# A change to a kernel

A Trainium2 kernel in raw Bass. Each change is traced through the code before it is run; then its result is given, and at the end why.

## The inputs

From the reference program:

~~~python
kernel_name = 'mk_seq_preln_d1_jaxref_r8_93ebb0'
_drawn_inputs = setup_inputs
def setup_inputs(seed: int=0):
    np.random.seed(seed)
    _w = jnp.asarray
    def _L0_attn_setup():
        import jax, jax.numpy as jnp
        import numpy as np
        from jax import lax
        N_EMBD = 128
        N_HEAD = 16
        HEAD_DIM = N_EMBD // N_HEAD
        EPS = 1e-06
        B, T = (4, 256)
        def _feature_map(x):
            return jax.nn.elu(x) + 1.0
        key = jax.random.key(seed)
        ks = jax.random.split(key, 5)
        scale = 1.0 / np.sqrt(N_EMBD)
        return {'x': jax.random.normal(ks[0], (B, T, N_EMBD), jnp.float32), 'W_attn': jax.random.normal(ks[1], (N_EMBD, 3 * N_EMBD), jnp.float32) * scale, 'b_attn': jax.random.normal(ks[2], (3 * N_EMBD,), jnp.float32) * 0.01, 'W_proj': jax.random.normal(ks[3], (N_EMBD, N_EMBD), jnp.float32) * scale, 'b_proj': jax.random.normal(ks[4], (N_EMBD,), jnp.float32) * 0.01}
    _L0_attn_in = _L0_attn_setup()
    def _L0_ffn_setup():
        import jax, jax.numpy as jnp
        import numpy as np
        B, S, D = (4, 256, 128)
        EXP = 4
        H = EXP * D
        E = 8
        TOP_K = 2
        key = jax.random.key(seed)
        ks = jax.random.split(key, 8)
        scale1 = 1.0 / np.sqrt(D)
        scale2 = 1.0 / np.sqrt(H)
        x = jax.random.normal(ks[0], (B, S, D), dtype=jnp.float32)
        W1 = jax.random.uniform(ks[1], (E, D, H), jnp.float32, -scale1, scale1)
        b1 = jax.random.uniform(ks[2], (E, H), jnp.float32, -scale1, scale1)
        W2 = jax.random.uniform(ks[3], (E, H, D), jnp.float32, -scale2, scale2)
        b2 = jax.random.uniform(ks[4], (E, D), jnp.float32, -scale2, scale2)
        Wr = jax.random.uniform(ks[5], (D, E), jnp.float32, -scale1, scale1)
        br = jax.random.uniform(ks[6], (E,), jnp.float32, -scale1, scale1)
        return {'input_emb': x, 'W1': W1, 'b1': b1, 'W2': W2, 'b2': b2, 'Wr': Wr, 'br': br}
    _L0_ffn_in = _L0_ffn_setup()
    _d = {'L0_attn_x': _L0_attn_in['x'], 'L0_attn_W_attn': _L0_attn_in['W_attn'], 'L0_attn_b_attn': _L0_attn_in['b_attn'], 'L0_attn_W_proj': _L0_attn_in['W_proj'], 'L0_attn_b_proj': _L0_attn_in['b_proj'], 'L0_ffn_W1': _L0_ffn_in['W1'], 'L0_ffn_b1': _L0_ffn_in['b1'], 'L0_ffn_W2': _L0_ffn_in['W2'], 'L0_ffn_b2': _L0_ffn_in['b2'], 'L0_ffn_Wr': _L0_ffn_in['Wr'], 'L0_ffn_br': _L0_ffn_in['br']}
    _x0 = _d['L0_attn_x']
    _d['L0_attn_x'] = jax.random.normal(jax.random.fold_in(jax.random.key(seed), 1), (16, 256, 128), dtype=_x0.dtype)
    del _x0
    return _d
def setup_inputs(seed=0):
    import zlib
    import numpy as np
    out = dict(_drawn_inputs(seed))
    spreads = {}
    factors = {'L0_attn_b_attn': 3.594, 'L0_attn_b_proj': 3.761, 'L0_ffn_b1': 3.826, 'L0_ffn_b2': 3.225}
    for name, (base, spread) in spreads.items():
        noise = np.random.default_rng([zlib.crc32(name.encode()), seed]).standard_normal(out[name].shape)
        drawn = base * np.exp(spread * noise) if base else spread * noise
        out[name] = jnp.asarray(drawn.astype(out[name].dtype))
    for name, factor in factors.items():
        out[name] = (out[name] * factor).astype(out[name].dtype)
    return out
~~~

## The kernel

This version passes the check below. Parts that the changes do not touch are left out, as marked.

~~~python
from contextlib import ExitStack
import concourse.bass as bass
from concourse import mybir
F32 = mybir.dt.float32
F16 = mybir.dt.float16
BF16 = mybir.dt.bfloat16
I32 = mybir.dt.int32
ALU = mybir.AluOpType
ACT = mybir.ActivationFunctionType
AX = mybir.AxisListType
def block_kernel(nc, x_d, wqkv_d, bqkv_d, wproj_d, bproj_d, w1_d, b1_d, w2_d, b2_d, wr_d, br_d, out_d):
    P = 128
    SEQS, T, D = x_d.shape
    NT = SEQS * T // P
    U = SEQS
    TPU = T // P
    H, DH = 16, D // 16
    E, _, HID = w1_d.shape
    HC = HID // P
    DV = DH + 1
    KV = DV * DH
    LN_EPS, DEN_EPS = 1e-5, 1e-6
    LOADS = 4
# ... lines 24 to 37 stand in the diff
        def sem(name):
            return ctx.enter_context(nc.semaphore(name))
        ps = ctx.enter_context(nc.psum_tensor("ps", [P, 8, 512], F32))
        x = sb("x", [P, NT, D])
        wqkv = sb("wqkv", [P, 3 * D])
        bqkv = sb("bqkv", [P, 3 * D])
        wproj = sb("wproj", [P, D])
# ... lines 45 to 47 left out
        w1h = sb("w1h", [P, E, HID], F16)
        w1l = sb("w1l", [P, E, HID], F16)
        w2h = sb("w2h", [P, E, HC, D], F16)
        w2l = sb("w2l", [P, E, HC, D], F16)
# ... lines 52 to 54 left out
        b1s = sb("b1s", [P, E * HC])
        b2p = sb("b2p", [3, E, D], BF16)
        ones3 = sb("ones3", [3, P], BF16)
        ident = sb("ident", [P, P])
# ... lines 59 to 62 left out
        iota = sb("iota", [P, E])
# ... lines 64 to 66 left out
        xn_s = sb("xn_s", [P, 2, TPU, D])
        xT_s = sb("xT_s", [P, 2, T])
        work = sb("work", [P, 2 * H * KV])
        qk = sb("qk", [P, NT, 2 * D])
        vaug = sb("vaug", [P, NT, H, DV])
        kv_s = sb("kv_s", [P, 2, TPU, H, KV])
# ... lines 73 to 102 stand in the diff
        stats_done = sem("stats_done")
        rstd_done = sem("rstd_done")
# ... lines 105 to 123 left out
        x2_done = sem("x2_done")
        var2_done = sem("var2_done")
# ... lines 126 to 138 stand in the diff
        wmax_done = sem("wmax_done")
        wall_done = sem("wall_done")
        scale_done = sem("scale_done")
        whi_done = sem("whi_done")
# ... lines 143 to 156 stand in the diff
                    body(it * 2 + par, par)
        def tiles(t, u):
            return t[:, bass.ds(u * TPU, TPU)]
        @block.sync
        def _(sp):
            for g in range(LOADS):
                sp.dma_start(x[:, g * TPL:(g + 1) * TPL, :], xv[:, g * TPL:(g + 1) * TPL, :]).then_inc(x_in[g], 16)
            sp.dma_start(wf[:, 0, :].rearrange("p (e h) -> p e h", e=E), w1_d.rearrange("e d h -> d e h")).then_inc(w1_in, 16)
            sp.dma_start(wf[:, 1, :].rearrange("p (e c d) -> p e c d", e=E, c=HC),
                         w2_d.rearrange("e (c p) d -> p e c d", p=P)).then_inc(w2_in, 16)
            sp.wait_ge(pfx_done, NT + 2 * TPU)
            sp.dma_start(b2r, b2_d.rearrange("e d -> (e d)").unsqueeze(0)).then_inc(small_in[6], 16)
# ... lines 169 to 178 stand in the diff
            nc.gpsimd.memset(ones[:], 1.0).then_inc(pchain, 1)
            nc.gpsimd.memset(ones3[:], 1.0).then_inc(const_done, 1)
            nc.gpsimd.memset(neghalf[:], -0.5).then_inc(const_done, 1)
            nc.gpsimd.memset(vaug[:, :, :, DH:DV], 1.0).then_inc(const_done, 1)
            nc.gpsimd.iota(iota_i[:], [[1, E]], base=0, channel_multiplier=0).then_inc(pchain, 1)
            pool.wait_ge(pchain, 3)
            nc.gpsimd.affine_select(out=ident[:], in_=ident[:], compare_op=ALU.not_equal, fill=1.0, base=0,
                                    pattern=[[-1, P]], channel_multiplier=1).then_inc(const_done, 1)
# ... lines 187 to 192 stand in the diff
            def kv_products(u, par):
                pool.wait_ge(phi_done, u + 3)
                pool.wait_ge(pfx_done, u * 2 + 2)
                for a in range(TPU):
                    k = qk[:, bass.ds(u * TPU + a, 1), D:2 * D].rearrange("p a (h i) -> p (a h) i", i=DH)
                    v = vaug[:, bass.ds(u * TPU + a, 1), :, :].rearrange("p a h j -> p (a h) j")
                    nc.gpsimd.tensor_tensor(kv_s[:, par, a].rearrange("p h (j i) -> p h j i", j=DV),
                                            k.unsqueeze(2).broadcast_to([P, H, DV, DH]),
                                            v.unsqueeze(3).broadcast_to([P, H, DV, DH]), ALU.mult).then_inc(kv_done, 1)
            units(pool, kv_products, 0, U // 2)
            pool.wait_ge(wmax_done, 3)
            nc.gpsimd.partition_all_reduce(sc[:, 4:7], sc[:, 0:3], P, bass.bass_isa.ReduceOp.max).then_inc(wall_done, 1)
            units(pool, kv_products, U // 2, U)
            pool.wait_ge(small_in[1], 16)
            for g in range(LOADS):
                xg = x[:, g * TPL:(g + 1) * TPL, :]
# ... lines 209 to 214 stand in the diff
            act.dma_start(bqkv[:, :], bqkv_d.partition_broadcast(P)).then_inc(small_in[0], 16)
            act.dma_start(bproj[:, :], bproj_d.partition_broadcast(P)).then_inc(small_in[1], 16)
# ... lines 217 to 221 left out
            nc.scalar.activation(b1T[:, :], ps[:, 6, 0:E * HC], ACT.Copy).then_inc(b1T_out, 1)
# ... lines 223 to 245 left out
            nc.scalar.activation(b1s[:], b1T[:], ACT.Abs).then_inc(wabs_done, 1)
            act.wait_ge(scale_done, 1)
            nc.scalar.activation(w1h[:].rearrange("p e h -> p (e h)"), wf[:, 0], ACT.Copy, scale=sc[:, 12:13]).then_inc(whi_done, 1)
            nc.scalar.activation(w2h[:].rearrange("p e c d -> p (e c d)"), wf[:, 1], ACT.Copy, scale=sc[:, 13:14]).then_inc(whi_done, 1)
            nc.scalar.activation(b1s[:], b1T[:], ACT.Copy, scale=sc[:, 17:18]).then_inc(achain, 1)
            def copy_yT(u, par):
                act.wait_ge(yT_done, u + 1)
                act.wait_ge(proj_done, u + 1)
# ... lines 254 to 281 stand in the diff
            def link(ins):
                count["chain"] += 1
# ... lines 284 to 291 stand in the diff
                with dve.Fori(0, TPL // 4) as i:
                    for j in range(4):
                        t = i * 4 + (j + g * TPL)
                        nc.vector.bn_stats(st[:, bass.ds(t, 1), :].rearrange("p a s -> p (a s)"),
                                           x[:, bass.ds(t, 1), :].rearrange("p a d -> p (a d)")).then_inc(bn_done, 1)
            dve.wait_ge(bn_done, NT)
# ... lines 298 to 311 left out
            def norm(u, par, which, done):
                for a in range(TPU):
                    t = u * TPU + a
                    ins = nc.vector.tensor_scalar(xn_s[:, par, a], x[:, bass.ds(t, 1), :].rearrange("p a d -> p (a d)"),
# ... lines 316 to 350 left out
            def attend(u, par):
                for a in range(TPU):
# ... lines 353 to 356 left out
                    for g, (h0, h1) in enumerate(HEADS):
                        n = h1 - h0
                        ins = nc.vector.tensor_tensor(
# ... lines 360 to 363 left out
                for a in range(TPU):
                    t = u * TPU + a
                    dve.wait_ge(m_done, t + 3)
                    nc.vector.tensor_reduce(nd[:, bass.ds(t, 1), :].rearrange("p a n -> p (a n)"),
                                            m_s[:, a].rearrange("p (n i) -> p n i", i=DH), AX.X, ALU.add).then_inc(red_done, 1)
            dve.wait_ge(phi_done, U + 2)
            units(dve, attend, 0, U)
            dve.wait_ge(wall_done, 1)
            i32 = lambda a, b: sc[:, a:b].bitcast(I32)
# ... lines 373 to 387 stand in the diff
            ndv = nd[:, :, :].rearrange("p t (h j) -> p t h j", j=DV)
            link(nc.vector.tensor_scalar(rd[:, :, :], ndv[:, :, :, DH], DEN_EPS, None, ALU.add))
            link(nc.vector.reciprocal(rd[:, :, :], rd[:, :, :]))
            dve.wait_ge(xb_done, LOADS)
            def quotient(u, par):
                nc.vector.tensor_tensor(xn_s[:, par].rearrange("p a (h j) -> p a h j", j=DH),
# ... lines 394 to 423 left out
            nc.vector.tensor_tensor(b2hml[:, 2], b2f, b2hml[:, 1], ALU.subtract).then_inc(b2_done, 1)
            dve.wait_ge(b2_done, 1)
            dve.wait_ge(rstd_done, 2)
            norm(0, 0, 1, norm2_done)
            norm(1, 1, 1, norm2_done)
            dve.wait_ge(small_in[4], 16)
# ... lines 430 to 440 stand in the diff
                for par in range(2):
                    u = it * 2 + par
                    dve.wait_ge(lg_done, u + 3)
                    nc.vector.tensor_tensor(tiles(lg, u), ps[:, 6 + par, 0:TPU * E].rearrange("p (a e) -> p a e", a=TPU),
                                            br[:, :].unsqueeze(1).broadcast_to([P, TPU, E]), ALU.add).then_inc(lgs_done, 1)
            with dve.Fori(0, U // 2 - 1) as it:
# ... lines 447 to 449 left out
            over_e = lambda a: a.unsqueeze(2).broadcast_to([P, NT, E])
# ... lines 451 to 462 left out
            link(nc.vector.scalar_tensor_tensor(out=r8[:, 2], in0=r8[:, 1], scalar=-3.4e38, in1=r8[:, 2],
                                                op0=ALU.mult, op1=ALU.add))
            top(r8[:, 2], r1[:, 1, :], r1[:, 6, :], r8[:, 0], r8[:, 3])
            nc.vector.tensor_tensor(r1[:, 3, :], r1[:, 1, :], r1[:, 0, :], ALU.subtract).then_inc(gap_done, 1)
            dve.wait_ge(gexp_done, 1)
            link(nc.vector.tensor_scalar(r1[:, 2, :], r1[:, 4, :], 1.0, None, ALU.add))
# ... lines 469 to 503 stand in the diff
            pe.wait_ge(small_in[5], 16)
            nc.tensor.transpose(ps[:, 6, 0:E * HC], b1r[:, :], ident[0:E * HC, 0:E * HC]).then_inc(b1T_done, 1)
            def turn(bank, par, done):
                for a in range(TPU):
                    ins = nc.tensor.transpose(ps[:, bank, a * P:(a + 1) * P], xn_s[:, par, a], ident[:, :])
                ins.then_inc(done, 1)
# ... lines 510 to 515 left out
            def qkv(it, last):
                for par in range(2):
# ... lines 518 to 520 left out
                    for a in range(TPU):
                        ins = nc.tensor.matmul(ps[:, 2 + 2 * par + a, 0:3 * D], xT_s[:, par, a * P:(a + 1) * P], wqkv[:, :],
# ... lines 523 to 531 left out
            def prefix(u, par):
                for a in range(TPU):
                    pe.wait_ge(kv_done, u * TPU + (a + 1))
                    pe.wait_ge(m_done, u * TPU + (a + 1))
                    for g, (h0, h1) in enumerate(HEADS):
# ... lines 537 to 540 left out
                        ins = nc.tensor.matmul(o, tri[:, :], kv[a], start=(a == 0), stop=True)
# ... lines 542 to 549 left out
            def proj(it, last):
                for par in range(2):
# ... lines 552 to 554 left out
                    for a in range(TPU):
                        ins = nc.tensor.matmul(ps[:, 2 + par, a * P:(a + 1) * P], xT_s[:, par, a * P:(a + 1) * P], wproj[:, :],
# ... lines 557 to 570 left out
            def router(it, last):
                for par in range(2):
                    u = it * 2 + par
                    pe.wait_ge(x2T_out, u + 1)
                    pe.wait_ge(lgs_done, u + 1)
                    for a in range(TPU):
                        ins = nc.tensor.matmul(ps[:, 6 + par, a * E:(a + 1) * E], xT_s[:, par, a * P:(a + 1) * P], wr[:, :],
                                               start=True, stop=True)
# ... lines 579 to 619 stand in the diff
    import numpy as _np
    import concourse.bacc as _bacc
# ... lines 622 to 633 left out
~~~

## The check

Each version is built for the chip and then run in the instruction-level simulator with its race detector on. The run must end, and the outputs must be finite and agree with the reference within bounds. A version can fail by a data race, a semaphore race, a deadlock, NaN or inf, wrong values, a read of memory that it has not written, or a refusal by the build. The simulator fills memory that was never written with NaN and refuses most reads of bytes that still belong to an earlier tile.

## Change 1, to the kernel above

~~~diff
--- before.py
+++ after.py
@@ -24,14 +24,29 @@
     TPL = NT // LOADS
     assert TPU == 2 and D == P and U % 2 == 0
     HEADS = [(0, 6), (6, 11), (11, 16)]
-    X_SCALE = 2.0 ** 11
+    X_SCALE = 2.0 ** 4
     W_TOP = 2.0 ** 9
     H_TOP = 2.0 ** 14
-    TOK = 512
-    NB = NT * P // TOK
-    SUB = TOK // P
+    TOP = 2
+    RT = [18, NT - 18]
+    R = len(RT)
+    T0 = [sum(RT[:r]) for r in range(R)]
+    RB = [TOP * n + E - 1 for n in RT]
+    B0 = [sum(RB[:r]) for r in range(R)]
+    NBLK = sum(RB)
+    BODY = 6
+    ITERS = NBLK // BODY
+    MIX_FROM = RB[0] // BODY
+    MIX = RT[0] // (ITERS - MIX_FROM)
+    TAIL = 7
+    DEPTH = 3
+    MID = NT * P // 2
+    assert NBLK % BODY == 0 and MIX * (ITERS - MIX_FROM) == RT[0] and RT[1] % TAIL == 0
     xv = x_d.rearrange("s (a p) d -> p (s a) d", p=P)
     ov = out_d.rearrange("s (a p) d -> p (s a) d", p=P)
+    x2_rows = nc.dram_tensor("x2_rows", [NT * P, D], F32).ap()
+    y_rows = nc.dram_tensor("y_rows", [NBLK * P, D], F32).ap()
+    x2v = x2_rows.rearrange("(t p) c -> p t c", p=P)
     with ExitStack() as ctx:
         def sb(name, shape, dt=F32):
             return ctx.enter_context(nc.sbuf_tensor(name, shape, dt))
@@ -73,30 +88,75 @@
         nd = sb("nd", [P, NT, H * DV])
         rd = sb("rd", [P, NT, H])
         lg = sb("lg", [P, NT, E])
-        r8 = sb("r8", [P, 5, NT, E])
+        r8 = sb("r8", [P, 4, NT, E])
         r1 = sb("r1", [P, 8, NT])
-        routed = sb("routed", [P, NT, E])
+        ident_h = sb("ident_h", [P, P], F16)
+        ones_h = sb("ones_h", [P, P], F16)
+        before_h = sb("before_h", [P, P], F16)
+        count_i = sb("count_i", [P, P], I32)
+        slot_of = sb("slot_of", [P, P], F16)
+        block_of = sb("block_of", [P, NBLK], F16)
+        block_f = sb("block_f", [P, NBLK])
+        full_at = sb("full_at", [P, max(RT)])
+        token_of = sb("token_of", [P, NT], F16)
+        in_round = sb("in_round", [P, E, NT])
+        in_row = sb("in_row", [P, R, E])
         b2hml = sb("b2hml", [1, 3, E * D], BF16)
         sc = sb("sc", [P, 24])
         ndf = nd[:, :, :].rearrange("p t n -> p (t n)")
-        xTh = ndf[:, 0:NT * P // 2].bitcast(F16)
-        xTl = ndf[:, NT * P // 2:NT * P].bitcast(F16)
         kvf = kv_s[:, :, :, :, :].rearrange("p b a h n -> p (b a h n)")
         b2r, b2s, b2f = (kvf[0:1, n * E * D:(n + 1) * E * D] for n in range(3))
         te = work[:, 0:4 * T * 2].rearrange("p (w a t d) -> p w a t d", w=2, a=2, t=TPU)
         t_s, e_s = te[:, 0], te[:, 1]
         m_s = work[:, :].rearrange("p (a n) -> p a n", a=2)
-        h32 = qk[:, 0:16, :].rearrange("p (b c n) d -> p b c (n d)", b=2, c=HC)
-        hh = vaug[:, 0:15, :, :].rearrange("p t h d -> p (t h d)")[:, 0:2048].bitcast(F16).rearrange(
-            "p (b c n) -> p b c n", b=2, c=HC)
-        hl = vaug[:, 15:31, :, :].rearrange("p t h d -> p (t h d)")[:, 0:2048].bitcast(F16).rearrange(
-            "p (b c n) -> p b c n", b=2, c=HC)
+        def places(region):
+            at = [0]
+            def place(n, dt=F32):
+                words = n if dt in (F32, I32) else n // 2
+                at[0] += words
+                assert at[0] <= region.shape[1]
+                v = region[:, at[0] - words:at[0]]
+                return v if dt == F32 else v.bitcast(dt)
+            return place
+        in_qk = places(qk[:, :, :].rearrange("p t d -> p (t d)"))
+        x2_words = in_qk(2 * TPU * D)
+        x2row = x2_words.bitcast(F16).rearrange("p (b a c) -> p b a c", b=2, a=TPU)
+        slot_hot = in_qk(TOP * NT * P, F16).rearrange("p (c t s) -> p c t s", c=TOP, t=NT)
+        HB = RB[0] + 1
+        block_hot = in_qk(TOP * NT * HB, F16).rearrange("p (c t n) -> p c t n", c=TOP, t=NT)
+        block_eq = in_qk(TOP * NT * HB, F16).rearrange("p (c t n) -> p c t n", c=TOP, t=NT)
+        in_nd = places(ndf)
+        xg_words = in_nd(BODY * D)
+        xg = xg_words.bitcast(F16).rearrange("p (b c) -> p b c", b=BODY)
+        xgT = in_nd(DEPTH * 2 * P, F16).rearrange("p (b c) -> p b c", b=DEPTH)
+        pre = in_nd(DEPTH * HC * P).rearrange("p (b c n) -> p b c n", b=DEPTH, c=HC)
+        hh = in_nd(DEPTH * HC * P, F16).rearrange("p (b c n) -> p b c n", b=DEPTH, c=HC)
+        hl = in_nd(DEPTH * HC * P, F16).rearrange("p (b c n) -> p b c n", b=DEPTH, c=HC)
+        in_v = places(vaug[:, :, :, :].rearrange("p t h d -> p (t h d)"))
+        ysb = in_v(DEPTH * D).rearrange("p (b d) -> p b d", b=DEPTH)
+        yg = in_v(TAIL * TOP * D).rearrange("p (b c d) -> p b c d", b=TAIL, c=TOP)
+        ids = in_v(NBLK, I32)
+        ix = in_v(BODY, I32)
+        ixy = in_v(TAIL * TOP, I32).rearrange("p (b c) -> p b c", b=TAIL)
+        expert_i = in_v(NBLK, I32)
+        pos_i = in_v(NT * TOP, I32).rearrange("p (t c) -> p t c", c=TOP)
+        part_i = in_v(2 * NT * TOP, I32).rearrange("p (w t c) -> p w t c", w=2, c=TOP)
+        part_h = in_v(2 * NT * TOP, F16).rearrange("p (w t c) -> p w t c", w=2, c=TOP)
+        pos_f = in_v(NT * TOP).rearrange("p (t c) -> p t c", c=TOP)
+        picked = in_v(NT * E, F16).rearrange("p (t e) -> p t e", e=E)
+        tot, upto, ahead = (in_v(E * NT).rearrange("p (e t) -> p e t", e=E) for _ in range(3))
+        pos8 = in_v(NT * E).rearrange("p (t e) -> p t e", e=E)
+        cnt, nblk, ends, base = (in_v(R * E).rearrange("p (r e) -> p r e", r=R) for _ in range(4))
+        full = in_v(R * E * max(RT)).rearrange("p (r e j) -> p r e j", r=R, e=E)
+        slot_past = in_qk(RB[0] * E)
+        expert_f = in_qk(NBLK)
         x_in = [sem(f"x_in{g}") for g in range(LOADS)]
         wq_in = sem("wq_in")
         w1_in = sem("w1_in")
         w2_in = sem("w2_in")
         small_in = [sem(f"small_in{g}") for g in range(7)]
         const_done = sem("const_done")
+        table_done = sem("table_done")
         chain = sem("chain")
         pchain = sem("pchain")
         achain = sem("achain")
@@ -126,13 +186,10 @@
         norm2_done = sem("norm2_done")
         x2T_done = sem("x2T_done")
         x2T_out = sem("x2T_out")
-        xh_done = sem("xh_done")
-        xl_done = sem("xl_done")
         lg_done = sem("lg_done")
         lgs_done = sem("lgs_done")
         gap_done = sem("gap_done")
         gexp_done = sem("gexp_done")
-        routed_done = sem("routed_done")
         b1T_done = sem("b1T_done")
         b1T_out = sem("b1T_out")
         wabs_done = sem("wabs_done")
@@ -143,14 +200,37 @@
         wlo_done = sem("wlo_done")
         b2_done = sem("b2_done")
         b2_in = sem("b2_in")
+        out_done = sem("out_done")
+        xh_done = sem("xh_done")
+        xl_done = sem("xl_done")
+        x2_stored = [sem(f"x2_stored{b}") for b in range(2)]
+        picked_done = sem("picked_done")
+        count_done = sem("count_done")
+        part_done = sem("part_done")
+        slot_hot_done = sem("slot_hot_done")
+        block_eq_done = sem("block_eq_done")
+        block_hot_done = sem("block_hot_done")
+        inverse_done = sem("inverse_done")
+        ids_done = sem("ids_done")
+        expert_done = sem("expert_done")
+        ix_done = sem("ix_done")
+        ixy_done = sem("ixy_done")
+        gathered = [sem(f"gathered{b}") for b in range(BODY)]
+        turn_done = sem("turn_done")
+        turn_out = sem("turn_out")
         up_done = sem("up_done")
-        relu1_done = sem("relu1_done")
+        pre_done = sem("pre_done")
         hi_done = sem("hi_done")
         lo_done = sem("lo_done")
         down_done = sem("down_done")
-        acc_done = sem("acc_done")
-        out_done = sem("out_done")
+        y_out = sem("y_out")
+        y_stored = [sem(f"y_stored{b}") for b in range(DEPTH)]
+        y_gathered = [sem(f"y_gathered{b}") for b in range(TAIL)]
+        mix_half = sem("mix_half")
+        mix_done = sem("mix_done")
         block = ctx.enter_context(nc.Block())
+        def stored_before(n, b):
+            return len(range(b, n, DEPTH))
         def units(eng, body, first, end):
             with eng.Fori(first // 2, end // 2) as it:
                 for par in range(2):
@@ -169,10 +249,27 @@
             sp.wait_ge(b2_done, 1)
             for r in range(3):
                 sp.dma_start(b2p[r:r + 1, :, :].rearrange("p e d -> p (e d)"), b2hml[0:1, r, :]).then_inc(b2_in, 16)
-            for b in range(NB):
-                sp.wait_ge(acc_done, (b + 1) * E * SUB + 2 * SUB)
-                sp.dma_start(ov[:, b * SUB:(b + 1) * SUB, :], x[:, b * SUB:(b + 1) * SUB, :]).then_inc(out_done, 16)
-            sp.wait_ge(out_done, 16 * NB)
+            def store_x2(u, par):
+                sp.wait_ge(xl_done, u + 1)
+                sp.dma_start(x2v[:, bass.ds(u * TPU, TPU), :], x2_words.rearrange("p (b a d) -> p b a d", b=2, a=TPU)[:, par]).then_inc(x2_stored[par], 16)
+            units(sp, store_x2, 0, U)
+            def store_y(n, j):
+                sp.wait_ge(y_out, n + 3)
+                sp.dma_start(y_rows[bass.ds(n * P, P), :], ysb[:, j % DEPTH]).then_inc(y_stored[j % DEPTH], 16)
+            def store_out(t, n):
+                sp.wait_ge(mix_done, t + (n + TAIL))
+                sp.dma_start(ov[:, bass.ds(t, n), :], x[:, bass.ds(t, n), :]).then_inc(out_done, 16)
+            with sp.Fori(0, MIX_FROM) as it:
+                for j in range(BODY):
+                    store_y(it * BODY + j, j)
+            with sp.Fori(MIX_FROM, ITERS) as it:
+                for j in range(BODY):
+                    store_y(it * BODY + j, j)
+                store_out(it * MIX + (-MIX_FROM * MIX), MIX)
+            with sp.Fori(0, RT[1] // TAIL) as it:
+                for s in range(TAIL):
+                    store_out(it * TAIL + (T0[1] + s), 1)
+            sp.wait_ge(out_done, 16 * (ITERS - MIX_FROM + RT[1]))
         @block.gpsimd
         def _(pool):
             nc.gpsimd.memset(ident[:], 0.0).then_inc(pchain, 1)
@@ -187,6 +284,26 @@
             nc.gpsimd.affine_select(out=tri[:], in_=ones[:], compare_op=ALU.is_ge, fill=0.0, base=0,
                                     pattern=[[1, P]], channel_multiplier=-1).then_inc(const_done, 1)
             nc.gpsimd.tensor_copy(iota[:], iota_i[:]).then_inc(const_done, 1)
+            nc.gpsimd.memset(ones_h[:], 1.0).then_inc(table_done, 1)
+            nc.gpsimd.memset(in_round[:], 1.0).then_inc(table_done, 1)
+            nc.gpsimd.memset(in_row[:], 1.0).then_inc(table_done, 1)
+            nc.gpsimd.iota(count_i[:], [[1, P]], base=0, channel_multiplier=0).then_inc(table_done, 1)
+            pool.wait_ge(const_done, 6)
+            pool.wait_ge(table_done, 4)
+            nc.gpsimd.tensor_copy(ident_h[:], ident[:]).then_inc(table_done, 1)
+            nc.gpsimd.affine_select(out=before_h[:], in_=ones_h[:], compare_op=ALU.is_ge, fill=0.0, base=-1,
+                                    pattern=[[1, P]], channel_multiplier=-1).then_inc(table_done, 1)
+            for r in range(R):
+                nc.gpsimd.memset(in_round[:, :, T0[r]:T0[r] + 1], 0.0).then_inc(table_done, 1)
+            nc.gpsimd.memset(in_row[:, :, 0:1], 0.0).then_inc(table_done, 1)
+            nc.gpsimd.tensor_copy(slot_of[:], count_i[:]).then_inc(table_done, 1)
+            nc.gpsimd.tensor_copy(block_of[:], count_i[:, 0:NBLK]).then_inc(table_done, 1)
+            nc.gpsimd.tensor_copy(block_f[:], count_i[:, 0:NBLK]).then_inc(table_done, 1)
+            nc.gpsimd.tensor_scalar(full_at[:], count_i[:, 0:max(RT)], float(P), None, ALU.mult).then_inc(table_done, 1)
+            pool.wait_ge(table_done, 13)
+            nc.gpsimd.iota(count_i[:, 0:NT], [[P, NT]], base=-MID, channel_multiplier=1).then_inc(table_done, 1)
+            pool.wait_ge(table_done, 14)
+            nc.gpsimd.tensor_copy(token_of[:], count_i[:, 0:NT]).then_inc(table_done, 1)
             pool.wait_ge(const_done, 6)
             pool.wait_ge(stats_done, 1)
             nc.gpsimd.tensor_tensor(rstd[:, 0, :], lnt[:, 4, :], neghalf[:], ALU.pow).then_inc(rstd_done, 1)
@@ -209,6 +326,50 @@
                 nc.gpsimd.tensor_tensor(xg, xg, bproj[:, :].unsqueeze(1).broadcast_to([P, TPL, D]), ALU.add).then_inc(xb_done, 1)
             pool.wait_ge(var2_done, 1)
             nc.gpsimd.tensor_tensor(rstd[:, 1, :], lnt[:, 4, :], neghalf[:], ALU.pow).then_inc(rstd_done, 1)
+            for r in range(R):
+                rt = slice(T0[r], T0[r] + RT[r])
+                for c in range(TOP):
+                    pool.wait_ge(block_eq_done, r * TOP + (c + 1))
+                    nc.gpsimd.tensor_tensor(block_hot[:, c, rt, 0:RB[r]], block_eq[:, c, rt, 0:RB[r]],
+                                            token_of[:, rt].unsqueeze(2).broadcast_to([P, RT[r], RB[r]]),
+                                            ALU.mult).then_inc(block_hot_done, 1)
+            for b in range(2):
+                pool.wait_ge(x2_stored[b], 16 * (U // 2 + 1))
+            def gather_x(n, j):
+                pool.wait_ge(turn_done, n + 1)
+                nc.gpsimd.tensor_copy(ix[:, j:j + 1], ids[:, bass.ds(n, 1)]).then_inc(ix_done, 1)
+                pool.wait_ge(ix_done, n + 1)
+                pool.nop(nofuse=True)
+                nc.gpsimd.indirect_dma_start(out=xg_words[:, j * D:(j + 1) * D], out_offset=None, in_=x2_rows,
+                                             in_offset=bass.IndirectOffsetOnAxis(ap=ix[:, j:j + 1], axis=0)).then_inc(gathered[j], 16)
+            def gather_y(t, s, slots, rows):
+                pool.wait_ge(mix_done, t + (1 + TAIL - slots))
+                nc.gpsimd.tensor_copy(ixy[:, s, :], pos_i[:, bass.ds(t, 1), :].rearrange("p a c -> p (a c)")).then_inc(ixy_done, 1)
+                pool.wait_ge(ixy_done, t + 1)
+                pool.nop(nofuse=True)
+                for c in range(TOP):
+                    nc.gpsimd.indirect_dma_start(out=yg[:, s, c], out_offset=None, in_=rows,
+                                                 in_offset=bass.IndirectOffsetOnAxis(ap=ixy[:, s, c:c + 1], axis=0)
+                                                 ).then_inc(y_gathered[s], 16)
+            pool.wait_ge(ids_done, 1)
+            with pool.Fori(0, MIX_FROM) as it:
+                for j in range(BODY):
+                    gather_x(it * BODY + j, j)
+            def mixed(it):
+                for j in range(BODY):
+                    gather_x(it * BODY + j, j)
+                for b in range(DEPTH):
+                    pool.wait_ge(y_stored[b], 16 * (1 + stored_before(RB[0], b)))
+                for s in range(MIX):
+                    gather_y(it * MIX + (s - MIX_FROM * MIX), s, MIX, y_rows[0:RB[0] * P, :])
+            pool.wait_ge(ids_done, 2)
+            with pool.Fori(MIX_FROM, ITERS) as it:
+                mixed(it)
+            for b in range(DEPTH):
+                pool.wait_ge(y_stored[b], 16 * (1 + stored_before(NBLK, b)))
+            with pool.Fori(0, RT[1] // TAIL) as it:
+                for s in range(TAIL):
+                    gather_y(it * TAIL + (T0[1] + s), (s + MIX) % TAIL, TAIL, y_rows)
         @block.scalar
         def _(act):
             act.dma_start(wqkv[:, :], wqkv_d).then_inc(wq_in, 16)
@@ -254,28 +415,43 @@
                 nc.scalar.activation(xT_s[:, par, :], ps[:, par, 0:T], ACT.Copy).then_inc(yT_out, 1)
             units(act, copy_yT, 0, U)
             def copy_x2T(u, par):
+                act.wait_ge(norm2_done, u + 1)
+                act.wait_ge(x2_stored[par], (u - par) * 8 + 16)
+                nc.scalar.activation(x2row[:, par, :, 0:D], xn_s[:, par], ACT.Copy, scale=X_SCALE).then_inc(xh_done, 1)
                 act.wait_ge(x2T_done, u + 1)
                 act.wait_ge(lg_done, u + 1)
-                act.wait_ge(xl_done, u + 1)
                 nc.scalar.activation(xT_s[:, par, :], ps[:, 4 + par, 0:T], ACT.Copy).then_inc(x2T_out, 1)
-                nc.scalar.activation(xTh[:, bass.ds(u * T, T)], ps[:, 4 + par, 0:T], ACT.Copy, scale=X_SCALE).then_inc(xh_done, 1)
             units(act, copy_x2T, 0, U)
             act.wait_ge(gap_done, 1)
             nc.scalar.activation(r1[:, 4, :], r1[:, 3, :], ACT.Exp).then_inc(gexp_done, 1)
             act.wait_ge(achain, 1)
-            def hidden(b, e):
-                for c in range(HC):
-                    n = b * (E * HC) + (e * HC + c)
-                    act.wait_ge(up_done, n + 1)
-                    act.wait_ge(lo_done, n + 1)
-                    nc.scalar.activation(h32[:, e % 2, c], ps[:, c, :], ACT.Relu, bias=b1s[:, e * HC + c:e * HC + c + 1],
-                                         scale=sc[:, 18:19]).then_inc(relu1_done, 1)
-                    act.wait_ge(relu1_done, n + HC + 1)
-                    act.wait_ge(down_done, b * E + (e + 1))
-                    nc.scalar.activation(hh[:, e % 2, c], h32[:, e % 2, c], ACT.Copy).then_inc(hi_done, 1)
-            with act.Fori(0, NB) as b:
-                for e in range(E):
-                    hidden(b, e)
+            def copy_turned(n, j):
+                act.wait_ge(turn_done, n + (BODY + 1))
+                act.wait_ge(up_done, n + 1)
+                nc.scalar.activation(xgT[:, j % DEPTH], ps[:, j % 2, 0:2 * P], ACT.Copy).then_inc(turn_out, 1)
+            def hidden_high(n, j):
+                act.wait_ge(pre_done, n + (DEPTH + 1))
+                act.wait_ge(down_done, n + 1)
+                nc.scalar.activation(hh[:, j % DEPTH], pre[:, j % DEPTH], ACT.Relu).then_inc(hi_done, 1)
+            def copy_y(it, j):
+                act.wait_ge(down_done, it * BODY + (j + DEPTH + 1))
+                act.wait_ge(y_stored[j % DEPTH], it * (16 * BODY // DEPTH) + 16 * (j // DEPTH + 1))
+                nc.scalar.activation(ysb[:, j % DEPTH], ps[:, 5 + j % 2, 0:D], ACT.Copy).then_inc(y_out, 1)
+            copy_turned(0, 0)
+            copy_turned(1, 1)
+            hidden_high(0, 0)
+            copy_turned(2, 2)
+            def act_steps(it, last):
+                for j in range(BODY):
+                    n = it * BODY + j
+                    if not last or j + 1 < BODY:
+                        hidden_high(n + 1, j + 1)
+                    copy_y(it, j)
+                    if not last or j + 3 < BODY:
+                        copy_turned(n + 3, j + 3)
+            with act.Fori(0, ITERS - 1) as it:
+                act_steps(it, False)
+            act_steps(ITERS - 1, True)
         @block.vector
         def _(dve):
             count = {"chain": 0}
@@ -284,8 +460,9 @@
                 ins.then_inc(chain, 1)
                 dve.wait_ge(chain, count["chain"])
             for s, n in ((qkv_free, 4), (phi_done, 2), (pfx_done, 2 * TPU), (m_done, 2), (red_done, 2), (proj_done, 2), (lg_done, 2),
-                         (xl_done, 2), (x2_done, 2), (lgs_done, 2), (relu1_done, HC), (lo_done, 2 * HC), (down_done, 2),
-                         (acc_done, 2 * SUB)):
+                         (x2_done, 2), (lgs_done, 2), (x2_stored[0], 16), (x2_stored[1], 16), (turn_done, BODY), (turn_out, 2),
+                         (up_done, DEPTH), (pre_done, DEPTH), (lo_done, DEPTH), (down_done, DEPTH), (y_out, 2), (mix_done, TAIL),
+                         *((s, 16) for s in y_stored)):
                 dve.sem_inc(s, n)
             for g in range(LOADS):
                 dve.wait_ge(x_in[g], 16)
@@ -373,15 +550,14 @@
             EXPONENT = 0x7F800000
             link(nc.vector.tensor_scalar(sc[:, 8:10], sc[:, 4:6], 1e-18, None, ALU.max))
             link(nc.vector.tensor_scalar(i32(10, 12), i32(8, 10), EXPONENT, None, ALU.bitwise_and))
-            link(nc.vector.reciprocal(sc[:, 8:10], sc[:, 10:12]))
-            link(nc.vector.tensor_scalar(sc[:, 12:14], sc[:, 8:10], W_TOP, None, ALU.mult))
             link(nc.vector.scalar_tensor_tensor(out=sc[:, 14:15], in0=sc[:, 10:11], scalar=2.0 * D, in1=sc[:, 6:7],
                                                 op0=ALU.mult, op1=ALU.add))
             link(nc.vector.tensor_scalar(i32(15, 16), i32(14, 15), EXPONENT, None, ALU.bitwise_and))
             link(nc.vector.reciprocal(sc[:, 16:17], sc[:, 15:16]))
+            link(nc.vector.reciprocal(sc[:, 9:10], sc[:, 11:12]))
+            link(nc.vector.tensor_scalar(sc[:, 13:14], sc[:, 9:10], W_TOP, None, ALU.mult))
             link(nc.vector.tensor_scalar(sc[:, 17:18], sc[:, 16:17], H_TOP, None, ALU.mult))
-            nc.vector.scalar_tensor_tensor(out=sc[:, 18:19], in0=sc[:, 17:18], scalar=1.0 / (W_TOP * X_SCALE),
-                                           in1=sc[:, 10:11], op0=ALU.mult, op1=ALU.mult)
+            link(nc.vector.tensor_scalar(sc[:, 12:13], sc[:, 17:18], 1.0 / X_SCALE, None, ALU.mult))
             link(nc.vector.tensor_tensor(sc[:, 19:20], sc[:, 17:18], sc[:, 13:14], ALU.mult))
             nc.vector.reciprocal(sc[:, 20:21], sc[:, 19:20]).then_inc(scale_done, 1)
             dve.wait_ge(red_done, NT + 2)
@@ -430,11 +606,12 @@
             def route(it, last):
                 for par in range(2):
                     u = it * 2 + par
+                    dve.wait_ge(xh_done, u + 1)
+                    nc.vector.scalar_tensor_tensor(out=x2row[:, par, :, D:2 * D], in0=xn_s[:, par], scalar=X_SCALE,
+                                                   in1=x2row[:, par, :, 0:D], op0=ALU.mult,
+                                                   op1=ALU.subtract).then_inc(xl_done, 1)
                     dve.wait_ge(x2T_out, u + 1)
-                    dve.wait_ge(xh_done, u + 1)
-                    nc.vector.scalar_tensor_tensor(out=xTl[:, bass.ds(u * T, T)], in0=xT_s[:, par], scalar=X_SCALE,
-                                                   in1=xTh[:, bass.ds(u * T, T)], op0=ALU.mult,
-                                                   op1=ALU.subtract).then_inc(xl_done, 1)
+                    dve.wait_ge(xl_done, u + 1)
                 if not last:
                     for par in range(2):
                         norm(it * 2 + par + 2, par, 1, norm2_done)
@@ -469,35 +646,106 @@
             link(nc.vector.reciprocal(r1[:, 7, :], r1[:, 2, :]))
             link(nc.vector.tensor_scalar(r1[:, 2, :], r1[:, 7, :], sc[:, 20:21], None, ALU.mult))
             link(nc.vector.tensor_tensor(r1[:, 7, :], r1[:, 2, :], r1[:, 4, :], ALU.mult))
-            link(nc.vector.tensor_tensor(r8[:, 1], r8[:, 1], over_e(r1[:, 2, :]), ALU.mult))
-            link(nc.vector.tensor_tensor(r8[:, 3], r8[:, 3], over_e(r1[:, 7, :]), ALU.mult))
-            link(nc.vector.tensor_tensor(routed[:, :, :], r8[:, 1], r8[:, 3], ALU.add))
+            nc.vector.tensor_tensor(picked, r8[:, 1], r8[:, 3], ALU.add).then_inc(picked_done, 1)
+            dve.wait_ge(count_done, 1)
+            flat = lambda v: v.rearrange("p a b -> p (a b)")
+            link(nc.vector.tensor_copy(tot, ps[:, 1, 0:NT * E].rearrange("p (t e) -> p e t", e=E)))
+            dve.wait_ge(table_done, 15)
+            link(nc.vector.tensor_tensor_scan(flat(upto), flat(in_round[:, :, :]), flat(tot), 0.0, ALU.mult, ALU.add))
+            for r in range(R):
+                nc.vector.tensor_copy(cnt[:, r, :], upto[:, :, T0[r] + RT[r] - 1]).then_inc(chain, 1)
+            count["chain"] += R
+            link(nc.vector.tensor_tensor(ahead, upto, tot, ALU.subtract))
+            link(nc.vector.tensor_tensor(full, cnt.unsqueeze(3).broadcast_to([P, R, E, max(RT)]),
+                                         full_at[:, :].unsqueeze(1).unsqueeze(1).broadcast_to([P, R, E, max(RT)]), ALU.is_gt))
+            link(nc.vector.tensor_reduce(nblk, full, AX.X, ALU.add))
+            link(nc.vector.tensor_tensor_scan(flat(ends), flat(in_row[:, :, :]), flat(nblk), 0.0, ALU.mult, ALU.add))
+            link(nc.vector.tensor_tensor(base, ends, nblk, ALU.subtract))
+            for r in range(R):
+                link(nc.vector.tensor_scalar(base[:, r, :], base[:, r, :], float(P), float(B0[r] * P), ALU.mult, ALU.add))
+            for r in range(R):
+                rt = slice(T0[r], T0[r] + RT[r])
+                link(nc.vector.tensor_tensor(ahead[:, :, rt], ahead[:, :, rt],
+                                             base[:, r, :].unsqueeze(2).broadcast_to([P, E, RT[r]]), ALU.add))
+            link(nc.vector.tensor_tensor(pos8, ps[:, 0, 0:NT * E].rearrange("p (t e) -> p t e", e=E),
+                                         ahead.rearrange("p e t -> p t e"), ALU.add))
+            for c, hot in enumerate((r8[:, 1], r8[:, 3])):
+                link(nc.vector.tensor_tensor(r8[:, 0], hot, pos8, ALU.mult))
+                link(nc.vector.tensor_reduce(pos_f[:, :, c], r8[:, 0], AX.X, ALU.add))
+            link(nc.vector.tensor_copy(pos_i, pos_f))
+            link(nc.vector.tensor_scalar(part_i[:, 0], pos_i, P - 1, None, ALU.bitwise_and))
+            link(nc.vector.tensor_scalar(part_i[:, 1], pos_i, P.bit_length() - 1, None, ALU.logical_shift_right))
+            nc.vector.tensor_copy(part_h, part_i).then_inc(part_done, 1)
+            dve.wait_ge(part_done, 1)
+            def slots(r):
+                rt = slice(T0[r], T0[r] + RT[r])
+                for c in range(TOP):
+                    nc.vector.tensor_tensor(block_eq[:, c, rt, 0:RB[r]],
+                                            block_of[:, B0[r]:B0[r] + RB[r]].unsqueeze(1).broadcast_to([P, RT[r], RB[r]]),
+                                            part_h[:, 1, rt, c].unsqueeze(2).broadcast_to([P, RT[r], RB[r]]),
+                                            ALU.is_equal).then_inc(block_eq_done, 1)
+                    nc.vector.tensor_tensor(slot_hot[:, c, rt, :], slot_of[:, :].unsqueeze(1).broadcast_to([P, RT[r], P]),
+                                            part_h[:, 0, rt, c].unsqueeze(2).broadcast_to([P, RT[r], P]),
+                                            ALU.is_equal).then_inc(slot_hot_done, 1)
+            def tokens(r):
+                dve.wait_ge(inverse_done, r + 1)
+                nc.vector.tensor_scalar(ids[:, B0[r]:B0[r] + RB[r]], ps[:, 7, 0:RB[r]], float(MID), None, ALU.add).then_inc(ids_done, 1)
+            slots(0)
+            slots(1)
+            for r in range(R):
+                past = slot_past[:, 0:RB[r] * E].rearrange("p (n e) -> p n e", e=E)
+                link(nc.vector.tensor_tensor(past, ends[:, r, :].unsqueeze(1).broadcast_to([P, RB[r], E]),
+                                             block_f[:, 0:RB[r]].unsqueeze(2).broadcast_to([P, RB[r], E]), ALU.is_le))
+                link(nc.vector.tensor_reduce(expert_f[:, B0[r]:B0[r] + RB[r]], past, AX.X, ALU.add))
+            nc.vector.tensor_scalar(expert_i, expert_f, float(E - 1), None, ALU.min).then_inc(expert_done, 1)
+            tokens(0)
             for w, (hi, lo) in enumerate(((w1h[:].rearrange("p e h -> p (e h)"), w1l[:].rearrange("p e h -> p (e h)")),
                                           (w2h[:].rearrange("p e c d -> p (e c d)"), w2l[:].rearrange("p e c d -> p (e c d)")))):
                 dve.wait_ge(whi_done, w + 1)
                 nc.vector.scalar_tensor_tensor(out=lo, in0=wf[:, w], scalar=sc[:, 12 + w:13 + w], in1=hi,
                                                op0=ALU.mult, op1=ALU.subtract).then_inc(wlo_done, 1)
-            def low(b, e):
-                for c in range(HC):
-                    n = b * (E * HC) + (e * HC + c)
-                    dve.wait_ge(hi_done, n + 1)
-                    dve.wait_ge(down_done, b * E + (e + 1))
-                    nc.vector.tensor_tensor(hl[:, e % 2, c], h32[:, e % 2, c], hh[:, e % 2, c], ALU.subtract).then_inc(lo_done, 1)
-            def gate(b, e):
-                dve.wait_ge(down_done, b * E + (e + 3))
-                for s in range(SUB):
-                    t = b * SUB + s
-                    dve.wait_ge(acc_done, (b * E + (e + 1)) * SUB + (s + 1))
-                    xt = x[:, bass.ds(t, 1), :].rearrange("p a d -> p (a d)")
-                    nc.vector.scalar_tensor_tensor(out=xt, in0=ps[:, 4 + e % 2, s * P:(s + 1) * P],
-                                                   scalar=routed[:, bass.ds(t, 1), e], in1=xt,
-                                                   op0=ALU.mult, op1=ALU.add).then_inc(acc_done, 1)
-            with dve.Fori(0, NB) as b:
-                for e in range(E):
-                    low(b, e)
-                    if e >= 1:
-                        gate(b, e - 1)
-                gate(b, E - 1)
+            tokens(1)
+            dve.wait_ge(expert_done, 1)
+            def hidden_pre(n, j):
+                dve.wait_ge(up_done, n + (DEPTH + 1))
+                dve.wait_ge(lo_done, n + 1)
+                e = dve.value_load(expert_i[0:1, bass.ds(n, 1)], min_val=0, max_val=E - 1)
+                nc.vector.tensor_tensor(pre[:, j % DEPTH], ps[:, 2 + j % DEPTH, :].rearrange("p (c n) -> p c n", c=HC),
+                                        b1s[:, bass.ds(e * HC, HC)].unsqueeze(2).broadcast_to([P, HC, P]),
+                                        ALU.add).then_inc(pre_done, 1)
+            def hidden_low(n, j):
+                dve.wait_ge(hi_done, n + 1)
+                dve.wait_ge(down_done, n + 1)
+                nc.vector.scalar_tensor_tensor(out=hl[:, j % DEPTH], in0=pre[:, j % DEPTH], scalar=0.0, in1=hh[:, j % DEPTH],
+                                               op0=ALU.max, op1=ALU.subtract).then_inc(lo_done, 1)
+            def mix(t, s, seen):
+                dve.wait_ge(y_gathered[s], seen)
+                xt = x[:, bass.ds(t, 1), :].rearrange("p a d -> p (a d)")
+                nc.vector.scalar_tensor_tensor(out=xt, in0=yg[:, s, 0], scalar=r1[:, 2, bass.ds(t, 1)], in1=xt,
+                                               op0=ALU.mult, op1=ALU.add).then_inc(mix_half, 1)
+                dve.wait_ge(mix_half, t + 1)
+                nc.vector.scalar_tensor_tensor(out=xt, in0=yg[:, s, 1], scalar=r1[:, 7, bass.ds(t, 1)], in1=xt,
+                                               op0=ALU.mult, op1=ALU.add).then_inc(mix_done, 1)
+            def dve_steps(it, mixing, last):
+                for j in range(BODY):
+                    n = it * BODY + j
+                    if not last or j + 1 < BODY:
+                        hidden_pre(n + 1, j + 1)
+                    hidden_low(n, j)
+                if mixing:
+                    for s in range(MIX):
+                        mix(it * MIX + (s - MIX_FROM * MIX), s, it * (16 * TOP) + (1 - MIX_FROM) * 16 * TOP)
+            hidden_pre(0, 0)
+            with dve.Fori(0, MIX_FROM) as it:
+                dve_steps(it, False, False)
+            with dve.Fori(MIX_FROM, ITERS - 1) as it:
+                dve_steps(it, True, False)
+            dve_steps(ITERS - 1, True, True)
+            with dve.Fori(0, RT[1] // TAIL) as it:
+                for s in range(TAIL):
+                    slot = (s + MIX) % TAIL
+                    before = (ITERS - MIX_FROM) if slot < MIX else 0
+                    mix(it * TAIL + (T0[1] + s), slot, it * (16 * TOP) + (before + 1) * 16 * TOP)
         @block.tensor
         def _(pe):
             pe.wait_ge(const_done, 6)
@@ -579,41 +827,79 @@
                     ins.then_inc(lg_done, 1)
                 if not last:
                     for par in range(2):
-                        pe.wait_ge(xh_done, it * 2 + (par + 1))
                         turn_x2(it * 2 + par + 2, par)
             with pe.Fori(0, U // 2 - 1) as it:
                 router(it, False)
             router(U // 2 - 1, True)
-            pe.wait_ge(xl_done, U + 2)
+            pe.wait_ge(table_done, 15)
+            pe.wait_ge(picked_done, 1)
+            nc.tensor.matmul(ps[:, 0, 0:NT * E], before_h[:, :], picked.rearrange("p t e -> p (t e)"), start=True, stop=True)
+            nc.tensor.matmul(ps[:, 1, 0:NT * E], ones_h[:, :], picked.rearrange("p t e -> p (t e)"),
+                             start=True, stop=True).then_inc(count_done, 1)
+            for r in range(R):
+                if r:
+                    pe.wait_ge(ids_done, r)
+                for c in range(TOP):
+                    pe.wait_ge(slot_hot_done, r * TOP + (c + 1))
+                    pe.wait_ge(block_hot_done, r * TOP + (c + 1))
+                    for t in range(T0[r], T0[r] + RT[r]):
+                        first, last = t == T0[r] and c == 0, t == T0[r] + RT[r] - 1 and c == TOP - 1
+                        ins = nc.tensor.matmul(ps[:, 7, 0:RB[r]], slot_hot[:, c, t, :], block_hot[:, c, t, 0:RB[r]],
+                                               start=first, stop=last)
+                ins.then_inc(inverse_done, 1)
             pe.wait_ge(wlo_done, 2)
             pe.wait_ge(b2_in, 16 * 3)
-            def up(b, e):
-                xh, xl = (v[:, bass.ds(b * TOK, TOK)] for v in (xTh, xTl))
+            pe.wait_ge(expert_done, 1)
+            def expert(n):
+                return pe.value_load(expert_i[0:1, bass.ds(n, 1)], min_val=0, max_val=E - 1)
+            def turn_block(it, j):
+                n = it * BODY + j
+                pe.wait_ge(gathered[j % BODY], (it + j // BODY) * 16 + 16)
+                pe.wait_ge(turn_out, n + 1)
+                for w in range(2):
+                    ins = nc.tensor.matmul(ps[:, j % 2, w * P:(w + 1) * P], xg[:, j % BODY, w * D:(w + 1) * D], ident_h[:, :],
+                                           start=True, stop=True)
+                ins.then_inc(turn_done, 1)
+            def up(n, j):
+                e = expert(n)
+                pe.wait_ge(turn_out, n + 3)
+                pe.wait_ge(pre_done, n + 1)
+                xh, xl = xgT[:, j % DEPTH, 0:P], xgT[:, j % DEPTH, P:2 * P]
                 for c in range(HC):
-                    n = b * (E * HC) + (e * HC + c)
-                    pe.wait_ge(relu1_done, n + 1)
-                    cs = slice(c * P, (c + 1) * P)
-                    nc.tensor.matmul(ps[:, c, :], w1h[:, e, cs], xh, start=True, stop=False)
-                    nc.tensor.matmul(ps[:, c, :], w1h[:, e, cs], xl, start=False, stop=False)
-                    nc.tensor.matmul(ps[:, c, :], w1l[:, e, cs], xh, start=False, stop=True).then_inc(up_done, 1)
-            def down(b, e):
-                pe.wait_ge(acc_done, (b * E + (e + 1)) * SUB)
-                pe.wait_ge(lo_done, (b * E + (e + 3)) * HC)
-                for s in range(SUB):
-                    o = ps[:, 4 + e % 2, s * P:(s + 1) * P]
-                    tok = slice(s * P, (s + 1) * P)
-                    nc.tensor.matmul(o, ones3[:, :], b2p[:, e, :], start=True, stop=False)
-                    for c in range(HC):
-                        nc.tensor.matmul(o, hh[:, e % 2, c, tok], w2h[:, e, c, :], start=False, stop=False)
-                        nc.tensor.matmul(o, hh[:, e % 2, c, tok], w2l[:, e, c, :], start=False, stop=False)
-                        ins = nc.tensor.matmul(o, hl[:, e % 2, c, tok], w2h[:, e, c, :], start=False, stop=(c == HC - 1))
+                    o = ps[:, 2 + j % DEPTH, c * P:(c + 1) * P]
+                    wh, wl = (w[:, bass.ds(e, 1), c * P:(c + 1) * P].rearrange("p a h -> p (a h)") for w in (w1h, w1l))
+                    nc.tensor.matmul(o, wh, xh, start=True, stop=False)
+                    nc.tensor.matmul(o, wh, xl, start=False, stop=False)
+                    ins = nc.tensor.matmul(o, wl, xh, start=False, stop=True)
+                ins.then_inc(up_done, 1)
+            def down(n, j):
+                e = expert(n)
+                pe.wait_ge(y_out, n + 1)
+                pe.wait_ge(lo_done, n + (DEPTH + 1))
+                o = ps[:, 5 + j % 2, 0:D]
+                nc.tensor.matmul(o, ones3[:, :], b2p[:, bass.ds(e, 1), :].rearrange("p a d -> p (a d)"), start=True, stop=False)
+                for c in range(HC):
+                    wh, wl = (w[:, bass.ds(e, 1), c, :].rearrange("p a d -> p (a d)") for w in (w2h, w2l))
+                    nc.tensor.matmul(o, hh[:, j % DEPTH, c], wh, start=False, stop=False)
+                    nc.tensor.matmul(o, hh[:, j % DEPTH, c], wl, start=False, stop=False)
+                    ins = nc.tensor.matmul(o, hl[:, j % DEPTH, c], wh, start=False, stop=(c == HC - 1))
                 ins.then_inc(down_done, 1)
-            with pe.Fori(0, NB) as b:
-                up(b, 0)
-                for e in range(E):
-                    if e + 1 < E:
-                        up(b, e + 1)
-                    down(b, e)
+            def pe_steps(it, last):
+                for j in range(BODY):
+                    n = it * BODY + j
+                    if not last or j + 2 < BODY:
+                        up(n + 2, j + 2)
+                    down(n, j)
+                    if not last or j + 3 < BODY:
+                        turn_block(it, j + 3)
+            turn_block(0, 0)
+            up(0, 0)
+            turn_block(0, 1)
+            up(1, 1)
+            turn_block(0, 2)
+            with pe.Fori(0, ITERS - 1) as it:
+                pe_steps(it, False)
+            pe_steps(ITERS - 1, True)
 _INS = ['L0_attn_x', 'L0_attn_W_attn', 'L0_attn_b_attn', 'L0_attn_W_proj', 'L0_attn_b_proj', 'L0_ffn_W1', 'L0_ffn_b1',
         'L0_ffn_W2', 'L0_ffn_b2', 'L0_ffn_Wr', 'L0_ffn_br']
 def kernel(**inputs):
~~~

### Trace

1. Hunks in order.
 - Constants: NT=32, RT=[18,14], T0=[0,18], RB=[43,35], B0=[0,43], NBLK=78, ITERS=13, MIX_FROM=7, MIX=3, TAIL=7, DEPTH=3. New DRAM `x2_rows`, `y_rows`.
 - Buffers: `r8` shrinks to 4 rows, `routed` goes, small tables arrive; `places` carves `qk`, `nd`, `vaug`.
 - Semaphores: many new; `xl_done` and `acc_done` lose their start values.
 - SP: `store_x2`, `store_y`, `store_out`.
 - Pool: tables, `block_hot`, `gather_x`, `gather_y`.
 - ACT: `x2row` high half, `copy_turned`, `hidden_high`, `copy_y`.
 - DVE: start values, `sc` algebra, counting, slots, expert ids, pre/low/mix.
 - PE: count (banks 0,1), inverse (7), turn (0,1), up (2-4), down (5,6).

2. Asserts: 78%6=0, 3*(13-7)=18, 14%7=0. They hold. `in_qk`: 512+4096+1408+1408+344+78=7846 of 8192 words. `in_nd`: 768+384+1536+768+768=4224 of 4608. `in_v` ends at 4176 of 4608. All fit.

3. SBUF total. The printed tensors, with `wf` taken as 32768 bytes, come to 207516: `x` 16384, weights 3584+32768+32768, `qk` 32768, `vaug`, `kv_s` and `nd` 18432 each, `work` 9216, `b2hml` 6144, new tables 3228 and the small ones. Left-out tensors (`bproj`, `b1r`, `ones`, `tri`, `st`, `lnt`, `rstd` and the like) look like about 4.1 KB, giving some 211.6 KB against about 212,800 bytes. Their exact shapes are not printed. Against the passing version the net growth is 3228-2048=1180 bytes. Tight, with about 1.2 KB left by this estimate; a residual risk of a refusal.

4. Do the aliases kill live data? `qk` and `vaug` are last read by attention and `kv_products`; DVE passes `xb_done`, which Pool increments after all `kv_products`, before norm2. ACT writes `x2row` after `norm2_done`. `nd` is consumed by the quotient on DVE before that too. Ordered.

5. x2 phase. u=0: ACT needs `norm2_done`≥1 and `x2_stored[0]`≥16 (start value), writes high; DVE needs `xh_done`≥1, writes low; SP needs `xl_done`≥1, stores. u=2: ACT needs 2*8+16=32, so the first store has landed. u=14: 128, seven stores plus start. `xn_s` is rewritten by `norm(u+2)` only after `x2T_out` and `xl_done`, which cover PE, ACT and DVE reads. PE lost `xh_done`: the second ACT read of bank 4+par it protected is gone, and router's `x2T_out` wait covers the remaining one.

6. Pool tables. `table_done`: 4 by the first wait, then 1+1+2+1+4=9 gives 13, iota 14, `token_of` 15. Pool itself never waits for 15 before `block_hot`, and consecutive Pool instructions are no barrier, as the Trainium skill's GPSIMD page warns. Is `token_of` unordered? `block_hot` waits on `block_eq_done`, from DVE after `dve.wait_ge(table_done, 15)`. Ordered through DVE.

7. Scaling. `sc[12]`=sc17/16, x is scaled by 16, so up gives h*sc17, matching `b1s`. With |w1|≤0.088, sc10=2^-4, sc14≈16.3, sc17=1024, sc12=64: w1h≤5.7, no fp16 overflow; x values times 16 stay in the hundreds. sc13 comes from sc11 and sc20=1/(sc17*sc13); gates `r1[2]`, `r1[7]` carry sc20. `b1s` is still made by ACT under `achain`. Values agree.

8. Counting. `before_h` keeps f-p-1≥0, so output m sums tokens k<m: exclusive rank. `in_round` is zero at tiles 0 and 18, resetting the scan per expert and round; `in_row` resets per round. `full` counts j with cnt>128j: a ceiling. Blocks ≤36+7=43 and ≤28+7=35. The `cnt` copies add R to `chain`; the next `link` waits for the total. Ids -2048..2047 and blocks ≤77 are exact in fp16. An empty slot yields 0+2048, a valid row, so the gather stays in bounds.

9. Inverse. One accumulation group per round in bank 7: `start` only at t=T0, c=0. Round 1 waits `ids_done`≥1, after DVE read bank 7. Bank 7's router logits were read before `picked_done`. Banks 0,1 are rewritten by turn after `expert_done`, later than DVE's reads of counts.

10. Pipeline waits, n=0, middle, last.
 - `gather_x`: `turn_done`≥n+1, start 6: n=6 needs turn 0. n=77 needs turn 71.
 - turn: `turn_out`≥n+1, start 2; copy: `turn_done`≥n+7 and `up_done`≥n+1, start 3.
 - up: `turn_out`≥n+3, `pre_done`≥n+1, start 3, frees bank 2+j%3.
 - pre: `up_done`≥n+4, `lo_done`≥n+1; high: `pre_done`≥n+4, `down_done`≥n+1; low: `hi_done`≥n+1.
 - down: `lo_done`≥n+4, `y_out`≥n+1, start 2. `copy_y`: n=3 needs `y_stored[0]`≥32, store 0; n=6 needs 48.
 Each slot is freed by its last reader. BODY=6 divides by 2 and 3, so slots agree across trips.
 In the up bank four groups follow each other, each complete before the next `start` clears the bits, as the skill's PSUM page describes; finished sums keep their data.

11. DMA semaphores. The skill's DMA page warns against two transfers filling one count. Each `gathered[j]` and `y_stored[b]` has one in flight. `y_gathered[s]` has two, waited only as the full 32. `out_done` is read only at the end: 16*(6+14)=320, matching 20 stores.

12. Mixing, it=7. Pool gathers 42-47, then waits for blocks up to 42: 15,14,14 stores, plus 16. t=0: `mix_done`≥5, start 7. DVE mixes t=0 with seen 32, after `hidden_pre(48)`, which needs gather 48. Does that circle? Pool's it=7 `gather_y` needs no mix, so Pool reaches gather 48 first. No cycle. SP's `store_out` blocks `store_y(48)`, which only `copy_y(51)` needs; the mixes precede that. it=8: t=3 needs `mix_done`≥8, mix 0 done.

13. Tail. t=18 uses slot 3, seen 32; t=22 uses slot 0, needs 23-7=16 mixes, covering t=15, and seen 7*32=224. t=25, slot 3, needs 19 mixes. t=31 uses slot 2, seen 256. All match. Reading `y_rows[0:RB[0]*P]` in the mixed trips stays clear of rows being stored for round 1.

14. Expert loads. `expert_i` is written once under `expert_done`, which PE and DVE await before `value_load`; the min with 7 keeps indices legal. Twelve PE loads per body use registers; how the builder frees them is not printed.

15. Weighing: no ordering, value or bounds fault appears. The riskiest access is the indirect read of `y_rows` while SP still stores, closed by `pool.wait_ge(y_stored[b], 16 * (1 + stored_before(RB[0], b)))`. What remains is a tight SBUF sum and register use at build. The forecast is a pass.

Verdict before the run: it passes the check (chance of passing: 77 in 100).

### Result

The version passed the check.

## Why change 1 passed

A near version failed with a data race:

~~~text
RaceCondition: Single-core race (core 0)
WRITE(vaug) without proper synchronization with prior op READ(vaug) that updates y_gathered0 to 16, but this WRITE only waited on y_gathered0 >= 0.
Prior Instruction I-837 :  PL DMACopy out=[dt.float32@vaug_set+384:[[4608, 128], [1, 128]]] in=[dt.float32@y_rows_set:[[128, 9984], [1, 128]], dt.int32@vaug_set+2260:[[4608, 128], [1, 1]], R[Pool_last_index_835]] queue=qPoolDynamic mode=Copy oob_is_err=True cce_op=AluOpType.bypass single_packet=False ant_dge_precooked=False  update:S[y_gathered0]+=16
[cut]
~~~

From that version to this one:

~~~diff
--- before.py
+++ after.py
@@ -343,11 +343,11 @@
                 nc.gpsimd.indirect_dma_start(out=xg_words[:, j * D:(j + 1) * D], out_offset=None, in_=x2_rows,
                                              in_offset=bass.IndirectOffsetOnAxis(ap=ix[:, j:j + 1], axis=0)).then_inc(gathered[j], 16)
-            def gather_y(t, s):
-                pool.wait_ge(mix_done, t + 1)
+            def gather_y(t, s, slots, rows):
+                pool.wait_ge(mix_done, t + (1 + TAIL - slots))
                 nc.gpsimd.tensor_copy(ixy[:, s, :], pos_i[:, bass.ds(t, 1), :].rearrange("p a c -> p (a c)")).then_inc(ixy_done, 1)
                 pool.wait_ge(ixy_done, t + 1)
                 pool.nop(nofuse=True)
                 for c in range(TOP):
-                    nc.gpsimd.indirect_dma_start(out=yg[:, s, c], out_offset=None, in_=y_rows,
+                    nc.gpsimd.indirect_dma_start(out=yg[:, s, c], out_offset=None, in_=rows,
                                                  in_offset=bass.IndirectOffsetOnAxis(ap=ixy[:, s, c:c + 1], axis=0)
                                                  ).then_inc(y_gathered[s], 16)
@@ -362,5 +362,5 @@
                     pool.wait_ge(y_stored[b], 16 * (1 + stored_before(RB[0], b)))
                 for s in range(MIX):
-                    gather_y(it * MIX + (s - MIX_FROM * MIX), s)
+                    gather_y(it * MIX + (s - MIX_FROM * MIX), s, MIX, y_rows[0:RB[0] * P, :])
             pool.wait_ge(ids_done, 2)
             with pool.Fori(MIX_FROM, ITERS) as it:
@@ -370,5 +370,5 @@
             with pool.Fori(0, RT[1] // TAIL) as it:
                 for s in range(TAIL):
-                    gather_y(it * TAIL + (T0[1] + s), s)
+                    gather_y(it * TAIL + (T0[1] + s), (s + MIX) % TAIL, TAIL, y_rows)
         @block.scalar
         def _(act):
@@ -744,6 +744,7 @@
             with dve.Fori(0, RT[1] // TAIL) as it:
                 for s in range(TAIL):
-                    before = (ITERS - MIX_FROM) if s < MIX else 0
-                    mix(it * TAIL + (T0[1] + s), s, it * (16 * TOP) + (before + 1) * 16 * TOP)
+                    slot = (s + MIX) % TAIL
+                    before = (ITERS - MIX_FROM) if slot < MIX else 0
+                    mix(it * TAIL + (T0[1] + s), slot, it * (16 * TOP) + (before + 1) * 16 * TOP)
         @block.tensor
         def _(pe):
~~~

The weakest place is the reuse of `yg` and `ixy` slots by `gather_y`, since the mixed trips use only 3 of the 7 slots. `mix_done` starts at 7 and tile t reuses the slot of tile t-3, so t-2 mixes must be finished.

`pool.wait_ge(mix_done, t + (1 + TAIL - slots))` with slots = 3 asks for t+5. For t=3 that is 8, so mix 0 is done; mix 0 waited for `y_gathered[0]` at 32, so both gathers had landed.

The near version asked for t+1. For t=3 that is 4, already met by the start value. Its message names a gather into `vaug_set+384`, which is `yg[:, 0, 0]`, with its index read at `vaug_set+2260`, which is `ixy[:, 0, 0:1]`. The writer is not printed; likely it is the `ixy[:, s, :]` copy of the next tile in slot 0, having waited only for `y_gathered0 >= 0`.

In the near version's tail, slot 0 at t=18 would need mix 15, but 19 gives only 12 mixes. The rotated slot `(s + MIX) % TAIL` puts t=18 in unused slot 3 and t=22 in slot 0, where 23 gives 16 mixes.

The deciding rule comes from the code and message: a slot may be rewritten only after its gathers and mix are done.

On a chip. No chip run of this version is shown, and a pass in the simulator leaves that open.

The trace in hindsight. The forecast was right. Steps 12 and 13 decided it: t=3 needs `mix_done` 8, t=22 needs 16 mixes, t=25 needs 19; all recount correctly, and the near version's race lies exactly there. One word in step 12 is too strong: `store_y(48)` is needed not only by `copy_y(51)` but also by Pool's last `y_stored` waits; those come after Pool's mixed trips, so the finding of no cycle stands. Step 15 named the indirect read of `y_rows` as the riskiest access; no run shown isolates that. Step 3 rested partly on left-out tensors, and step 14 left register release open; the pass shows that the build accepted both.

To carry over. When a ring is entered with fewer slots than the start value of its free-count semaphore, recompute the wait from the actual reuse distance, and recheck it where the code switches to the full ring.
